# A change to a kernel

A Trainium2 kernel in Tile for eight cores. Each change is traced through the code before it is run; then its result is given, and at the end why.

## The inputs

From the reference program:

~~~python
kernel_name = 'mk_xattn_ffn_d1_seqx_r2_6e91ce'
~~~

The reference program's inputs, by name, type and shape, before any split over the cores:

~~~text
x: bfloat16 [8, 512, 1024]
ctx_2048: bfloat16 [8, 512, 1024]
L0_xattn_time_decay: bfloat16 [1024]
L0_xattn_time_first: bfloat16 [1024]
L0_ffn_w_up: bfloat16 [2048, 1024]
L0_ffn_w_down: bfloat16 [1024, 2048]
~~~

## The kernel

This version passes the check below.

~~~python
import numpy as np
from contextlib import ExitStack
from concourse import mybir, bass
from concourse.masks import make_identity
from concourse.libnrt import PhysicalAddress, get_dma_mask_from_physical, logical_to_physical_core_id
AF = mybir.ActivationFunctionType
OP = mybir.AluOpType
AX = mybir.AxisListType
ET = mybir.EngineType
BF, F32, F16 = mybir.dt.bfloat16, mybir.dt.float32, mybir.dt.float16
G = [list(range(8))]
MAGIC = 1536.0
CFG = dict(
    hh="PPPV", num="PPPP", evq1="VVVV", evq2=["VV"] * 4, s1=[2, 2, 2, 2], s2=[3, 3, 3, 3], eps=0.15,
    bn="VVVV", xb="VVVV", y="VVVV", ternA="VVVV", ternC="VPPP", ev="----", ex="----", nh=[2, 1, 1, 1],
    bias=dict(W=100.0, A0=100.0, A1=40.0, A2=20.0, A3=0.0, F0=45.0, F1=25.0, F2=5.0, F3=0.0),
    pri={},
)
def input_shard_spec():
    c = ("core_a", "core_b", "hbm")
    return {
        "x": (c, None, None),
        "ctx_2048": (c, None, None),
        "L0_ffn_w_up": (c, None),
        "L0_ffn_w_down": (None, c),
    }
def hadamard(n):
    h = np.ones((1, 1), np.float32)
    while h.shape[0] < n:
        h = np.block([[h, h], [h, -h]])
    return h
class VT:
    def __init__(self, plan, pool, name):
        self.plan, self.pool, self.name, self.i, self.users, self.acc = plan, pool, name, None, [], []
    def __call__(self):
        return self.plan.slots[self.pool][self.i]
class Op:
    __slots__ = ("n", "eng", "cost", "lat", "fn", "pre", "suc", "vts", "pri", "tail", "start", "fin", "name", "st")
class Plan:
    def __init__(self, cfg):
        self.ops, self.slots, self.nslots, self.cfg, self.stage = [], {}, {}, cfg, "W"
    def vt(self, pool, name):
        return VT(self, pool, name)
    def op(self, eng, cost, fn, r=(), w=(), lat=0.0, name=""):
        o = Op()
        o.n, o.eng, o.cost, o.lat, o.fn, o.pre, o.suc, o.vts, o.name, o.st = len(self.ops), eng, cost, lat, fn, set(), [], [], name, self.stage
        for items, wr in ((r, False), (w, True)):
            for it in items:
                v, lo, hi = it if isinstance(it, tuple) else (it, 0, 1 << 30)
                for (p, pw, plo, phi) in v.acc:
                    if (wr or pw) and plo < hi and lo < phi and p is not o:
                        o.pre.add(p)
                v.acc.append((o, wr, lo, hi))
                if v.pool is not None and v not in o.vts:
                    o.vts.append(v)
                    v.users.append(o)
        self.ops.append(o)
        return o
    def solve(self):
        cfg = self.cfg
        for o in self.ops:
            for p in o.pre:
                p.suc.append(o)
        for o in reversed(self.ops):
            o.tail = o.cost + o.lat + max((s.tail + 0.15 for s in o.suc), default=0.0)
            o.pri = o.tail + cfg["bias"][o.st] + cfg["pri"].get(o.name, 0.0)
        npre = {o: len(o.pre) for o in self.ops}
        est = {o: 0.0 for o in self.ops}
        ready = {o for o in self.ops if not npre[o]}
        free = {}
        slot_t = {p: [0.0] * n for p, n in self.nslots.items()}
        held = {p: [None] * n for p, n in self.nslots.items()}
        left = {}
        out = []
        run, warm = 0.0, False
        while ready:
            cand = []
            for o in ready:
                t = max(est[o], free.get(o.eng, 0.0))
                need = {}
                ok = True
                for v in o.vts:
                    if v.i is None:
                        need[v.pool] = need.get(v.pool, 0) + 1
                for p, k in need.items():
                    av = sorted(slot_t[p][i] for i in range(self.nslots[p]) if held[p][i] is None)
                    if len(av) < k:
                        ok = False
                        break
                    t = max(t, av[k - 1])
                if ok:
                    cand.append((t, o))
            if not cand:
                raise RuntimeError("no step can run: " + ", ".join(sorted(o.name for o in ready)))
            t0 = min(t for t, _ in cand)
            e0 = min((t, -o.pri, o.n, o.eng) for t, o in cand)[3]
            t, o = max(((t, o) for t, o in cand if o.eng == e0 and t <= t0 + cfg["eps"]), key=lambda c: (c[1].pri, -c[1].n))
            for v in o.vts:
                if v.i is None:
                    v.i = min((i for i in range(self.nslots[v.pool]) if held[v.pool][i] is None), key=lambda i: slot_t[v.pool][i])
                    held[v.pool][v.i] = v
                    left[v] = len(v.users)
                    slot_t[v.pool][v.i] = 0.0
            cost = o.cost
            if o.eng == "PE":
                if t - free.get("PE", -9.0) > (1.7 if warm else 1.0):
                    run, warm = t, False
                warm = warm or t - run >= 3.4
                cost *= (1.234 if t > 40 else 1.0) if warm else 2.0
            o.start, o.fin = t, t + cost
            free[o.eng] = o.fin
            for v in o.vts:
                slot_t[v.pool][v.i] = max(slot_t[v.pool][v.i], o.fin + o.lat + 0.2)
                left[v] -= 1
                if not left[v]:
                    held[v.pool][v.i] = None
            ready.discard(o)
            out.append(o)
            for s in o.suc:
                if s.eng == o.eng:
                    lat = 0.0 if s.eng == "PE" else 0.1
                else:
                    lat = 0.22
                est[s] = max(est[s], o.fin + o.lat + lat)
                npre[s] -= 1
                if not npre[s]:
                    ready.add(s)
        assert len(out) == len(self.ops)
        self.order = sorted(out, key=lambda o: (o.start, o.n))
        self.span = max(o.fin + o.lat for o in out)
        return self.span
def kernel(tc, ins, outs):
    build(tc, ins, outs, CFG)
def build(tc, ins, outs, cfg, dry=False):
    P = Plan(cfg)
    op, vt = P.op, P.vt
    nc = tc.nc if not dry else None
    if not dry:
        V, S, Pl, T = nc.vector, nc.scalar, nc.gpsimd, nc.tensor
        out = outs[0]
        x_d, v_d = ins["x"][0], ins["ctx_2048"][0]
        wu_d, wd_d = ins["L0_ffn_w_up"], ins["L0_ffn_w_down"]
        td_d, tf_d = ins["L0_xattn_time_decay"], ins["L0_xattn_time_first"]
    P.nslots = dict(T=4, A=4, S=16, L=9, X=8, Q=2, R=3)
    ctx = ExitStack()
    t_ = {}
    class Fixed:
        def __init__(self, name):
            self.name = name
        def __call__(self):
            return t_[self.name]
    if not dry:
        cp = ctx.enter_context(tc.tile_pool(name="const", bufs=1))
        pp = ctx.enter_context(tc.tile_pool(name="psum", bufs=1, space=bass.MemoryType.PSUM))
        mk = lambda shape, dt, name: cp.tile(shape, dt, name=name)
        P.slots = dict(
            T=[pp.tile([128, 1024], BF, name=f"T{i}") for i in range(4)],
            A=[pp.tile([128, 512], F32, name=f"A{i}") for i in range(4)],
            S=[mk([128, 1024], BF, f"S{i}") for i in range(P.nslots["S"])],
            L=[mk([128, 2048], BF, f"L{i}") for i in range(P.nslots["L"])],
            X=[mk([128, 1040], BF, f"X{i}") for i in range(8)],
            Q=[mk([128, 1024], F16, f"Q{i}") for i in range(2)],
            R=[mk([128, 512], F16, f"R{i}") for i in range(P.nslots["R"])],
        )
    def fixed(name, shape, dt):
        v = VT(P, None, name)
        if not dry:
            t_[name] = mk(shape, dt, name)
        v.__class__ = FV
        return v
    class FV(VT):
        def __call__(self):
            return t_[self.name]
    b3 = lambda ap: ap.rearrange("p (b t) -> p b t", t=128)
    x3 = lambda ap: ap.rearrange("p (b t) -> p b t", t=130)
    P.stage = "W"
    xt = fixed("xt", [128, 4, 1024], BF)
    vtt = fixed("vt", [128, 4, 1024], BF)
    td, tf = fixed("td", [128, 8], BF), fixed("tf", [128, 8], BF)
    h16 = fixed("h16", [128, 128], BF)
    idb, idh = fixed("idb", [128, 128], BF), fixed("idh", [128, 128], F16)
    ones32 = fixed("ones32", [128, 128], F32)
    cst = fixed("cst", [128, 8], F32)
    HB = fixed("HB", [128, 4, 512], BF)
    dec, uu, upos = fixed("dec", [128, 8], F32), fixed("uu", [128, 8], F32), fixed("upos", [128, 8], F32)
    DEC = fixed("DEC", [128, 1040], F32)
    sm, sme = fixed("sm", [128, 4], F32), fixed("sme", [128, 8, 4], F32)
    tot, tot2 = fixed("tot", [128, 4], F32), fixed("tot2", [128, 2], F32)
    ws, winv = fixed("ws", [128, 2], F32), fixed("winv", [128, 2], F32)
    junk = fixed("junk", [128, 2048], BF)
    ev = [[fixed(f"ev{m}{h}", [128, 8, 1024], BF) for h in range(2)] for m in range(2)]
    big = fixed("big", [128, 8, 1024], BF)
    MAG, LNB, EPS, L32, NMG = (lambda: t_["cst"][:, 0:1]), (lambda: t_["cst"][:, 1:2]), (lambda: t_["cst"][:, 2:3]), (lambda: t_["cst"][:, 3:4]), (lambda: t_["cst"][:, 4:5])
    wur, wdr = vt("L", "wur"), vt("L", "wdr")
    dl = {}
    def load(v, cost, fn, name, w=None, r=()):
        dl[name] = op("D", cost, fn, r=r, w=[w or v], lat=2.0, name=name)
    def xload(j, which):
        src = (x_d if which == "x" else v_d).rearrange("(n p) c -> p n c", p=128)
        ins_ = nc.sync.dma_start(out=(xt if which == "x" else vtt)()[:, j, :], in_=src[:, j, :])
        if j >= 2:
            tc.add_manual_dep(ins_.ins, t_["tot_inst"].ins.name, mybir.DependencyInfo(mybir.DependencyClass.Sync, mybir.DependencyReason.DATA), reason="after the sums")
    op("P", 0.1, lambda: S.preload_act_table_set("natural_log_exp_and_others"), name="tab")
    load(wur, 1.56, lambda: nc.sync.dma_start(out=wur()[:].rearrange("p (n c) -> p n c", n=2), in_=wu_d.rearrange("(n p) c -> p n c", p=128)), "wur")
    load(wdr, 1.59, lambda: nc.scalar.dma_start(out=wdr()[:].rearrange("p (n c) -> p n c", n=8), in_=wd_d.rearrange("(n p) c -> p n c", p=128)), "wdr")
    load(None, 0.8, lambda: xload(0, "x"), "x0", w=(xt, 0, 1))
    load(h16, 0.1, lambda: nc.scalar.dma_start(out=h16()[:], in_=nc.inline_tensor(hadamard(128).astype(mybir.dt.np(BF)), name="hadamard128")[:]), "h16")
    def small_load(v, src):
        with nc.allow_non_contiguous_dma(reason="2 KB per-channel vectors"):
            nc.scalar.dma_start(out=v()[:], in_=src.rearrange("(b p) -> p b", p=128))
    load(td, 0.45, lambda: small_load(td, td_d), "td")
    load(tf, 0.45, lambda: small_load(tf, tf_d), "tf")
    load(None, 0.8, lambda: xload(0, "v"), "v0", w=(vtt, 0, 1))
    load(None, 0.8, lambda: xload(1, "x"), "x1", w=(xt, 1, 2))
    load(None, 0.8, lambda: xload(1, "v"), "v1", w=(vtt, 1, 2))
    def consts():
        for i, c in enumerate((MAGIC, 30 * np.log(2.0), 1e-5, -np.log(32.0), -MAGIC)):
            Pl.memset(cst()[:, i:i + 1], float(c))
    op("P", 0.3, consts, w=[cst], name="cst")
    op("P", 0.6, lambda: make_identity(nc, idb()[:]), w=[idb], name="idb")
    op("P", 0.25, lambda: Pl.tensor_copy(idh()[:], idb()[:]), r=[idb], w=[idh], name="idh")
    op("P", 0.15, lambda: Pl.memset(ones32()[:], 1.0), w=[ones32], name="ones")
    def zero_pads():
        for t in P.slots["X"]:
            Pl.memset(x3(t[:])[:, :, 0:2], 0.0)
        for t in P.slots["Q"]:
            Pl.memset(t[:, 0:2], MAGIC)
        Pl.memset(x3(DEC()[:])[:, :, 0:2], 0.0)
    pads = vt(None, "pads")
    pads.__class__ = FV
    op("P", 0.6, zero_pads, w=[pads, (DEC, 0, 1)], name="pads")
    h4 = hadamard(4)
    def mkHB(i):
        for j in range(4):
            Pl.tensor_scalar(HB()[:, i, j * 128:(j + 1) * 128], h16()[:], float(h4[j, i]), 0.0, OP.mult, OP.add)
    P.stage = "A0"
    for i in range(4):
        op("P", 1.05, lambda i=i: mkHB(i), r=[h16], w=[(HB, i, i + 1)], name=f"HB{i}")
    def mkdec():
        S.activation(dec()[:], td()[:], AF.Exp)
        S.activation(dec()[:], dec()[:], AF.Exp, scale=-1.0)
    op("S", 0.45, mkdec, r=[td], w=[dec], name="dec")
    op("V", 0.07, lambda: V.tensor_copy(uu()[:], tf()[:]), r=[tf], w=[uu], name="uu")
    op("V", 0.07, lambda: V.tensor_scalar(upos()[:], uu()[:], 0.0, None, OP.max), r=[uu], w=[upos], name="upos")
    op("P", 1.3, lambda: Pl.tensor_copy(x3(DEC()[:])[:, :, 2:130], dec()[:].unsqueeze(2).to_broadcast([128, 8, 128])), r=[dec], w=[(DEC, 1, 2)], name="DEC")
    P.stage = "W"
    st = {}
    def ents():
        st["wcm"] = tc.collective(replica_groups=G, shared_outs=[sme()[:]] + [e()[:] for m in ev for e in m], sems=5, stream="w")
        st["w"] = st["wcm"].__enter__()
    op("S", 1.85, lambda: S.activation(junk()[:], wur()[:], AF.Abs, accum_out=sm()[:, 0:1]), r=[wur], w=[(sm, 0, 1), junk], name="abs0")
    op("S", 0.95, lambda: S.activation(junk()[:, 0:1024], wdr()[:, 0:1024], AF.Abs, accum_out=sm()[:, 1:2]), r=[wdr], w=[(sm, 1, 2), junk], name="abs1")
    op("V", 1.13, lambda: V.tensor_reduce(sm()[:, 2:3], wdr()[:, 1024:2048], AX.X, OP.add, apply_absolute_value=True), r=[wdr], w=[(sm, 2, 3)], name="abs2")
    def send_s():
        cc = st["w"]
        inc = cc.remote_dma_broadcast_einops(sme()[:], sm()[:], remote_sem=cc.sems[4], repeat="R p f -> S p R f")
        cc.wait_inc(cc.sems[4], inc, acquire=[sme()[:]])
    went = vt(None, "went")
    went.__class__ = FV
    smz = op("P", 0.05, lambda: Pl.memset(sm()[:, 3:4], 0.0), w=[(sm, 3, 4)], name="smz")
    op("P", 0.3, ents, w=[went], name="went")
    op("P", 0.3, send_s, r=[sm, went], w=[sme], lat=2.6, name="send_s")
    def dotot():
        t_["tot_inst"] = V.tensor_reduce(tot()[:], sme()[:].rearrange("p r t -> p t r"), AX.X, OP.add)
    op("V", 0.1, dotot, r=[sme], w=[tot], name="tot")
    for j in (2, 3):
        load(None, 0.8, lambda j=j: xload(j, "x"), f"x{j}", w=(xt, j, j + 1), r=[tot])
        load(None, 0.8, lambda j=j: xload(j, "v"), f"v{j}", w=(vtt, j, j + 1), r=[tot])
    pst = vt("T", "pst")
    op("PE", 0.45, lambda: T.matmul(pst()[:, 0:8].bitcast(F32), ones32()[:], tot()[:], start=True, stop=True), r=[tot, ones32], w=[pst], name="pst")
    def dows():
        k = 1.0 / (2048 * 1024)
        ps = pst()[:, 0:8].bitcast(F32)
        V.tensor_copy(tot2()[:, 0:1], ps[:, 0:1])
        V.tensor_reduce(tot2()[:, 1:2], ps[:, 1:3], AX.X, OP.add)
        V.tensor_scalar(ws()[:], tot2()[:], k, 1e-5, OP.mult, OP.max)
        V.reciprocal(winv()[:], ws()[:])
    op("V", 0.6, dows, r=[pst], w=[ws, winv, tot2], name="ws")
    raws = {}
    for m in range(2):
        for h in range(2):
            pt = raws[m, h] = vt("A", f"wT{m}{h}")
            def tr(m=m, h=h, pt=pt):
                d = pt()[:].bitcast(BF)
                for cb in range(8):
                    if m == 0:
                        src = wur()[:, h * 1024 + cb * 128: h * 1024 + (cb + 1) * 128]
                    else:
                        src = wdr()[:, cb * 256 + h * 128: cb * 256 + (h + 1) * 128]
                    T.transpose(d[:, cb * 128:(cb + 1) * 128], src, idb()[:])
            op("PE", 0.43, tr, r=[(wur, wdr)[m], idb], w=[pt], name=f"wtr{m}{h}")
    for m in range(2):
        for h in range(2):
            pt, q, snd = raws[m, h], vt("S", f"wq{m}{h}"), vt("S", f"snd{m}{h}")
            te, tc_ = cfg["ternA"][m * 2 + h], cfg["ternC"][m * 2 + h]
            def tern(i, pt=pt, q=q, snd=snd, m=m, te=te, tc_=tc_):
                qa, raw = q()[:].bitcast(F16), pt()[:].bitcast(BF)
                if i == 0 and te == "S":
                    S.activation(qa, raw, AF.Identity, scale=winv()[:, m:m + 1], bias=MAG())
                elif i == 0:
                    V.tensor_scalar(qa, raw, winv()[:, m:m + 1], MAGIC, OP.mult, OP.add)
                elif i == 1:
                    V.tensor_scalar(qa, qa, MAGIC + 1, MAGIC - 1, OP.min, OP.max)
                else:
                    (Pl if tc_ == "P" else V).tensor_scalar(snd()[:], qa, 1.0, -MAGIC, OP.mult, OP.add)
            op(te, 1.2 if te == "S" else 0.42, lambda tern=tern: tern(0), r=[pt, winv, cst], w=[q], name=f"ternA{m}{h}")
            op("V", 0.36, lambda tern=tern: tern(1), r=[q], w=[q], name=f"ternB{m}{h}")
            op(tc_, 1.15 if tc_ == "P" else 0.36, lambda tern=tern: tern(2), r=[q], w=[snd], name=f"ternC{m}{h}")
            def send(m=m, h=h, snd=snd):
                cc = st["w"]
                s = cc.sems[m * 2 + h]
                e = ev[m][h]()[:]
                inc = cc.remote_dma_broadcast_einops(e, snd()[:], remote_sem=s, repeat="R p f -> S p R f")
                cc.wait_inc(s, inc, acquire=[e])
                if (m, h) == (1, 1):
                    st["wcm"].__exit__(None, None, None)
            tok = vt(None, f"tk{m}{h}")
            tok.__class__ = FV
            op("P", 0.15, send, r=[snd, went], w=[tok, went], name=f"wsend{m}{h}")
            op("D", 5.85, lambda: None, r=[tok, snd], w=[ev[m][h]], lat=2.2, name=f"wdma{m}{h}")
    P_, M_ = {}, {}
    x1_ = {}
    q1_, z1_ = {}, {}
    def small(name, n=1):
        return fixed(name, [128, n], F32)
    def tr8(dst, src, ident, dt=None):
        def f():
            d = dst()[:]
            if dt is not None:
                d = d.bitcast(dt)
            s = src()
            for b in range(8):
                T.transpose(d[:, b * 128:(b + 1) * 128], s[:, b * 128:(b + 1) * 128], ident()[:])
        return f
    def A(j):
        P.stage = f"A{j}"
        xj, vj = (xt, j, j + 1), (vtt, j, j + 1)
        stt, mv, rs = small(f"st{j}", 12), small(f"mv{j}", 2), small(f"rs{j}")
        if cfg["bn"][j] == "V":
            for h in range(2):
                op("V", 0.6, lambda h=h: V.bn_stats(stt()[:, h * 6:(h + 1) * 6], xt()[:, j, h * 512:(h + 1) * 512]), r=[xj], w=[(stt, h, h + 1)], name=f"bn{j}")
            op("V", 0.15, lambda: V.bn_aggr(mv()[:], stt()[:].rearrange("p (h s) -> p h s", h=2)), r=[stt], w=[mv], name=f"ag{j}")
        else:
            op("S", 1.15, lambda: S.activation(junk()[:, 0:1024], xt()[:, j, :], AF.Copy, scale=-1.0 / 1024, accum_out=stt()[:, 0:1]), r=[xj], w=[(stt, 0, 1)], name=f"bn{j}")
            op("S", 1.2, lambda: S.activation(junk()[:, 0:1024], xt()[:, j, :], AF.Square, bias=stt()[:, 0:1], accum_out=stt()[:, 1:2]), r=[xj, (stt, 0, 1)], w=[(stt, 1, 2)], name=f"bs{j}")
            op("V", 0.08, lambda: V.tensor_scalar(mv()[:, 0:1], stt()[:, 0:1], -1.0, None, OP.mult), r=[(stt, 0, 1)], w=[(mv, 0, 1)], name=f"ag{j}")
            op("V", 0.08, lambda: V.tensor_scalar(mv()[:, 1:2], stt()[:, 1:2], 1.0 / 1024, None, OP.mult), r=[(stt, 1, 2)], w=[(mv, 1, 2)], name=f"ah{j}")
        op("S", 0.2, lambda: S.activation(rs()[:], mv()[:, 1:2], AF.Ln, bias=EPS()), r=[mv, cst], w=[rs], name=f"rsl{j}")
        op("S", 0.2, lambda: S.activation(rs()[:], rs()[:], AF.Exp, scale=-0.5), r=[rs], w=[rs], name=f"rse{j}")
        k = vt("S", f"k{j}")
        op("V", 0.36, lambda: V.tensor_scalar(k()[:].bitcast(F16), xt()[:, j, :], mv()[:, 0:1], rs()[:], OP.subtract, OP.mult), r=[xj, mv, rs], w=[k], name=f"k{j}")
        kT = vt("T", f"kT{j}")
        op("PE", 0.43, tr8(kT, lambda: k()[:].bitcast(F16), idh, F16), r=[k, idh], w=[kT], name=f"kT{j}")
        M, nb1, nb2 = small(f"M{j}", 8), small(f"nb1{j}", 8), small(f"nb2{j}", 8)
        op("V", 1.15, lambda: V.tensor_reduce(M()[:], b3(kT()[:].bitcast(F16)), AX.X, OP.max), r=[kT], w=[M], name=f"M{j}")
        if j:
            Mp = M_[j - 1]
            al = small(f"al{j}", 8)
            op("V", 0.08, lambda: V.tensor_tensor(M()[:], M()[:], Mp()[:], OP.max), r=[M, Mp], w=[M], name=f"Mm{j}")
            op("V", 0.08, lambda: V.tensor_tensor(al()[:], Mp()[:], M()[:], OP.subtract), r=[M, Mp], w=[al], name=f"al{j}")
            op("S", 0.2, lambda: S.activation(al()[:], al()[:], AF.Exp), r=[al], w=[al], name=f"ale{j}")
        M_[j] = M
        op("V", 0.08, lambda: V.scalar_tensor_tensor(nb1()[:], M()[:], -1.0, upos()[:], OP.mult, OP.subtract), r=[M, upos], w=[nb1], name=f"nb1{j}")
        op("V", 0.08, lambda: V.tensor_tensor(nb2()[:], nb1()[:], uu()[:], OP.add), r=[nb1, uu], w=[nb2], name=f"nb2{j}")
        NH = cfg["nh"][j]
        nb = 8 // NH
        E1, E2 = vt("X", f"E1{j}"), vt("S", f"E2{j}")
        EV1, EV2 = vt("X", f"EV1{j}"), vt("S", f"EV2{j}")
        PD, PS = vt("X", f"PD{j}"), vt("X", f"PS{j}")
        ld, rd = vt("L", f"ld{j}"), vt("S", f"rd{j}")
        vT, xT, x1T = vt("T", f"vT{j}"), vt("T", f"xT{j}"), vt("S", f"x1T{j}")
        op("PE", 0.43, tr8(vT, lambda: vtt()[:, j, :], idb), r=[vj, idb], w=[vT], name=f"vT{j}")
        def evac(src, eng, name):
            if eng == "-":
                return src
            dst = vt("S", name)
            if eng == "S":
                op("S", 0.95, lambda: S.copy(dst()[:], src()[:]), r=[src], w=[dst], name=name)
            else:
                op("V", 0.36, lambda: V.tensor_copy(dst()[:], src()[:]), r=[src], w=[dst], name=name)
            return dst
        vT = evac(vT, cfg["ev"][j], f"vTs{j}")
        P_[j] = (PD, PS)
        tt = 1024 // NH
        cv, cp_, ca = 0.08 + tt / 1900.0, 0.1 + tt * 1.95e-3, 0.1 + tt / 1200.0
        for q in range(0, 8, 4):
            def e1(q=q):
                for b in range(q, q + 4):
                    S.activation(x3(E1()[:])[:, b, 2:130], kT()[:, b * 128:(b + 1) * 128].bitcast(F16), AF.Exp, bias=nb1()[:, b:b + 1])
            op("S", 1.0, e1, r=[kT, nb1, pads], w=[(E1, 100 + q, 104 + q)], name=f"E1{j}")
        for q in range(0, 8, 4):
            def e2(q=q):
                for b in range(q, q + 4):
                    S.activation(E2()[:, b * 128:(b + 1) * 128], kT()[:, b * 128:(b + 1) * 128].bitcast(F16), AF.Exp, bias=nb2()[:, b:b + 1])
            op("S", 1.0, e2, r=[kT, nb2], w=[(E2, q, q + 4)], name=f"E2{j}")
        if j:
            PDp, PSp = P_[j - 1]
            op("V", 0.09, lambda: V.tensor_tensor(x3(E1()[:])[:, :, 1], x3(PDp()[:])[:, :, 128], al()[:], OP.mult), r=[PDp, al], w=[(E1, 0, 8)], name=f"cD{j}")
            op("V", 0.09, lambda: V.tensor_tensor(x3(EV1()[:])[:, :, 1], x3(PSp()[:])[:, :, 128], al()[:], OP.mult), r=[PSp, al], w=[(EV1, 0, 8)], name=f"cS{j}")
        else:
            op("V", 0.07, lambda: V.memset(x3(E1()[:])[:, :, 1], 0.0), w=[(E1, 0, 8)], name="cD0")
            op("V", 0.07, lambda: V.memset(x3(EV1()[:])[:, :, 1], 0.0), w=[(EV1, 0, 8)], name="cS0")
        def scan(o, i, lo):
            a, z = lo * 130, (lo + nb) * 130
            V.tensor_tensor_scan(o()[:, a:z - 1], DEC()[:, a + 1:z], i()[:, a + 1:z], 0.0, OP.mult, OP.add)
        for lo in range(0, 8, nb):
            hi = lo + nb
            B, t_s = slice(lo, hi), slice(lo * 128, hi * 128)
            i1, i2 = (E1, 100 + lo, 100 + hi), (EV1, 100 + lo, 100 + hi)
            c1, c2 = (E1, lo, hi), (EV1, lo, hi)
            e2_, v2_ = (E2, lo, hi), (EV2, lo, hi)
            d_, s_ = (PD, lo, hi), (PS, lo, hi)
            op("V", cv, lambda B=B: V.tensor_tensor(x3(EV1()[:])[:, B, 2:130], x3(E1()[:])[:, B, 2:130], b3(vT()[:])[:, B, :], OP.mult), r=[i1, vT, pads], w=[i2], name=f"EV1{j}")
            op("V", 0.1 + tt * 2.1e-3, lambda lo=lo: scan(PD, E1, lo), r=[i1, c1, DEC], w=[d_], name=f"scD{j}")
            op("V", 0.1 + tt * 2.1e-3, lambda lo=lo: scan(PS, EV1, lo), r=[i2, c2, DEC], w=[s_], name=f"scS{j}")
            if j == 0:
                op("V", 0.07, lambda B=B: V.tensor_copy(x3(PD()[:])[:, B, 0], x3(E1()[:])[:, B, 2]), r=[i1], w=[d_], name="fD")
                op("V", 0.07, lambda B=B: V.tensor_copy(x3(PS()[:])[:, B, 0], x3(EV1()[:])[:, B, 2]), r=[i2], w=[s_], name="fS")
            op("V", cv, lambda t_s=t_s: V.tensor_tensor(EV2()[:, t_s], E2()[:, t_s], vT()[:, t_s], OP.mult), r=[e2_, vT], w=[v2_], name=f"EV2{j}")
            op("P", cp_, lambda B=B: Pl.tensor_tensor(b3(E2()[:])[:, B, :], x3(PD()[:])[:, B, 0:128], b3(E2()[:])[:, B, :], OP.add), r=[d_, e2_], w=[e2_], name=f"den{j}")
            ne = cfg["num"][j]
            op(ne, cp_ if ne == "P" else cv, lambda B=B, ne=ne: (Pl if ne == "P" else V).tensor_tensor(b3(EV2()[:])[:, B, :], x3(PS()[:])[:, B, 0:128], b3(EV2()[:])[:, B, :], OP.add), r=[s_, v2_], w=[v2_], name=f"num{j}")
            t2 = slice(lo * 256, hi * 256)
            op("S", ca, lambda t_s=t_s, t2=t2: S.activation(ld()[:, t2].bitcast(F32), E2()[:, t_s], AF.Ln, scale=float(2.0 ** 30)), r=[e2_], w=[(ld, lo, hi)], name=f"ld{j}")
            op("S", ca, lambda t_s=t_s, t2=t2: S.activation(rd()[:, t_s], ld()[:, t2].bitcast(F32), AF.Exp, scale=-1.0, bias=LNB()), r=[(ld, lo, hi), cst], w=[(rd, lo, hi)], name=f"rd{j}")
            ye = cfg["y"][j]
            op(ye, cp_ if ye == "P" else cv, lambda t_s=t_s, ye=ye: (Pl if ye == "P" else V).tensor_tensor(EV2()[:, t_s], EV2()[:, t_s], rd()[:, t_s], OP.mult), r=[v2_, (rd, lo, hi)], w=[v2_], name=f"y{j}")
        op("PE", 0.43, tr8(xT, lambda: xt()[:, j, :], idb), r=[xj, idb] + ([(rd, 8 - nb, 8)] if cfg["ex"][j] == "-" else []), w=[xT], name=f"xT{j}")
        xT = evac(xT, cfg["ex"][j], f"xTs{j}")
        for lo in range(0, 8, nb):
            t_s = slice(lo * 128, (lo + nb) * 128)
            op("V", cv, lambda t_s=t_s: V.tensor_tensor(x1T()[:, t_s], EV2()[:, t_s], xT()[:, t_s], OP.add), r=[(EV2, lo, lo + nb), xT], w=[(x1T, lo, lo + nb)], name=f"x1T{j}")
        x1p, x1 = vt("T", f"x1p{j}"), vt("S", f"x1{j}")
        op("PE", 0.43, tr8(x1p, lambda: x1T()[:], idb), r=[x1T, idb], w=[x1p], name=f"x1p{j}")
        op("S", 0.95, lambda: S.copy(x1()[:], x1p()[:]), r=[x1p], w=[x1], name=f"x1{j}")
        x1_[j] = x1
        xb = vt("S", f"xb{j}")
        xe = cfg["xb"][j]
        XE, xcost = (lambda: Pl if xe == "P" else V), 1.1 if xe == "P" else 0.34
        op(xe, xcost, lambda: XE().tensor_tensor(xb()[:, 0:512], x1T()[:, 0:512], x1T()[:, 512:1024], OP.add), r=[x1T], w=[(xb, 0, 1)], name=f"xb{j}")
        op(xe, xcost, lambda: XE().tensor_tensor(xb()[:, 512:1024], x1T()[:, 0:512], x1T()[:, 512:1024], OP.subtract), r=[x1T], w=[(xb, 1, 2)], name=f"xb{j}")
        am, ss = small(f"am{j}", 2), small(f"ss{j}", 2)
        gs = [vt("A", f"g{j}{h}") for h in range(2)]
        s1 = cfg["s1"][j]
        two = s1 >= 2
        if two:
            xc = vt("S", f"xc{j}")
            q4 = lambda v: v()[:].rearrange("p (a b n) -> p a b n", a=2, b=2)
            op("V", 0.34, lambda: V.tensor_tensor(q4(xc)[:, :, 0, :], q4(xb)[:, :, 0, :], q4(xb)[:, :, 1, :], OP.add), r=[xb], w=[(xc, 0, 1)], name=f"xc{j}")
            op("V", 0.34, lambda: V.tensor_tensor(q4(xc)[:, :, 1, :], q4(xb)[:, :, 0, :], q4(xb)[:, :, 1, :], OP.subtract), r=[xb], w=[(xc, 1, 2)], name=f"xc{j}")
        if s1 == 3:
            xd, xc2 = vt("S", f"xd{j}"), xc
            q8 = lambda v: v()[:].rearrange("p (a b n) -> p a b n", a=4, b=2)
            op("V", 0.34, lambda: V.tensor_tensor(q8(xd)[:, :, 0, :], q8(xc2)[:, :, 0, :], q8(xc2)[:, :, 1, :], OP.add), r=[xc2], w=[(xd, 0, 1)], name=f"xd{j}")
            op("V", 0.34, lambda: V.tensor_tensor(q8(xd)[:, :, 1, :], q8(xc2)[:, :, 0, :], q8(xc2)[:, :, 1, :], OP.subtract), r=[xc2], w=[(xd, 1, 2)], name=f"xd{j}")
            xc = xd
        def gmm(h):
            if s1 == 3:
                for i in range(4):
                    n = h * 4 + i
                    T.matmul(gs[h]()[:, i * 128:(i + 1) * 128], xc()[:, n * 128:(n + 1) * 128], HB()[:, 0, 0:128], start=True, stop=True)
            elif two:
                for g in range(2):
                    for i in range(2):
                        n = h * 4 + g * 2 + i
                        T.matmul(gs[h]()[:, g * 256:(g + 1) * 256], xc()[:, n * 128:(n + 1) * 128], HB()[:, i, 0:256], start=(i == 0), stop=(i == 1))
            else:
                for i in range(4):
                    T.matmul(gs[h]()[:], xb()[:, (h * 4 + i) * 128:(h * 4 + i + 1) * 128], HB()[:, i, :], start=(i == 0), stop=(i == 3))
        for h in range(2):
            lo = 1 - h
            op("PE", (0, 0.86, 0.43, 0.22)[s1], lambda h=h: gmm(h), r=[xc if two else (xb, h, h + 1), HB], w=[gs[h]], name=f"g{j}")
            op("S", 0.6, lambda h=h, lo=lo: S.activation(junk()[:, lo:512], gs[h]()[:, lo:512], AF.Square, accum_out=ss()[:, h:h + 1]), r=[gs[h]], w=[(ss, h, h + 1)], name=f"sq{j}")
            op("V", 0.6, lambda h=h, lo=lo: V.tensor_reduce(am()[:, h:h + 1], gs[h]()[:, lo:512], AX.X, OP.max, apply_absolute_value=True), r=[gs[h]], w=[(am, h, h + 1)], name=f"am{j}")
        amx, var, r2, t1, it, qs, z1, K = (small(f"{n}{j}") for n in ("amx", "var", "r2", "t1", "it", "qs", "z1", "K"))
        op("V", 0.08, lambda: V.tensor_tensor(var()[:], ss()[:, 0:1], ss()[:, 1:2], OP.add), r=[ss], w=[var], name=f"var{j}")
        op("S", 0.2, lambda: S.activation(r2()[:], var()[:], AF.Ln, scale=float(2.0 ** -20), bias=EPS()), r=[var, cst], w=[r2], name=f"r2l{j}")
        op("S", 0.2, lambda: S.activation(r2()[:], r2()[:], AF.Exp, scale=-0.5, bias=L32()), r=[r2, cst], w=[r2], name=f"r2e{j}")
        op("V", 0.08, lambda: V.tensor_tensor(amx()[:], am()[:, 0:1], am()[:, 1:2], OP.max), r=[am], w=[amx], name=f"amx{j}")
        op("V", 0.08, lambda: V.tensor_scalar(t1()[:], amx()[:], r2()[:], 1e-5, OP.mult, OP.max), r=[amx, r2], w=[t1], name=f"t1{j}")
        op("V", 0.08, lambda: V.reciprocal(it()[:], t1()[:]), r=[t1], w=[it], name=f"it{j}")
        op("V", 0.08, lambda: V.tensor_scalar(qs()[:], it()[:], r2()[:], 127.0, OP.mult, OP.mult), r=[it, r2], w=[qs], name=f"qs{j}")
        op("V", 0.08, lambda: V.tensor_scalar(z1()[:], t1()[:], ws()[:, 0:1], 1.0 / 127, OP.mult, OP.mult), r=[t1, ws], w=[z1], name=f"z1{j}")
        op("V", 0.08, lambda: V.scalar_tensor_tensor(K()[:], z1()[:], float(64.0 / np.sqrt(2048.0)), z1()[:], OP.mult, OP.mult), r=[z1], w=[K], name=f"K{j}")
        q16 = vt("Q", f"q16{j}")
        for h in range(2):
            lo = 1 - h
            op("S", 0.62, lambda h=h, lo=lo: S.activation(q16()[:, h * 512 + lo:(h + 1) * 512], gs[h]()[:, lo:512], AF.Identity, scale=qs()[:], bias=MAG()), r=[gs[h], qs, cst, pads], w=[(q16, h, h + 1)], name=f"q16{j}")
        qT, q1 = vt("T", f"qT{j}"), vt("S", f"q1{j}")
        op("PE", 0.43, tr8(qT, lambda: q16()[:], idh, F16), r=[q16, idh], w=[qT], name=f"qT{j}")
        if cfg["evq1"][j] == "V":
            op("V", 0.36, lambda: V.tensor_scalar(q1()[:], qT()[:].bitcast(F16), -MAGIC, None, OP.add), r=[qT], w=[q1], name=f"q1{j}")
        else:
            op("S", 1.0, lambda: S.activation(q1()[:], qT()[:].bitcast(F16), AF.Identity, bias=NMG()), r=[qT, cst], w=[q1], name=f"q1{j}")
        q1_[j], z1_[j] = q1, K
    ov = None if dry else out.rearrange("r (n p) c -> p r n c", p=128)
    def F(j):
        P.stage = f"F{j}"
        q1, K, x1 = q1_[j], z1_[j], x1_[j]
        hh, hA = vt("L", f"hh{j}"), vt("L", f"hA{j}")
        def bf(dst, src, lo, n):
            a, b = slice(lo * 128, (lo + n) * 128), slice((lo + n) * 128, (lo + 2 * n) * 128)
            c = 0.07 + n * 128 / 1920.0
            op("V", c, lambda: V.tensor_tensor(dst()[:, a], src()[:, a], src()[:, b], OP.add), r=[(src, lo, lo + 2 * n)], w=[(dst, lo, lo + n)], name=f"bf{j}")
            op("V", c, lambda: V.tensor_tensor(dst()[:, b], src()[:, a], src()[:, b], OP.subtract), r=[(src, lo, lo + 2 * n)], w=[(dst, lo + n, lo + 2 * n)], name=f"bf{j}")
        s2 = cfg["s2"][j]
        def bf4(dst, src, lo, n=2):
            c = 0.07 + 4 * 128 / 1920.0
            s = lambda v: v()[:, lo * 128:(lo + 8) * 128].rearrange("p (a b t) -> p a b t", a=n, b=2)
            op("V", c, lambda: V.tensor_tensor(s(dst)[:, :, 0, :], s(src)[:, :, 0, :], s(src)[:, :, 1, :], OP.add), r=[(src, lo, lo + 8)], w=[(dst, lo, lo + 8)], name=f"bg{j}")
            op("V", c, lambda: V.tensor_tensor(s(dst)[:, :, 1, :], s(src)[:, :, 0, :], s(src)[:, :, 1, :], OP.subtract), r=[(src, lo, lo + 8)], w=[(dst, lo, lo + 8)], name=f"bg{j}")
        for half in range(2):
            e = ev[0][half]
            for q in range(2):
                acc, r = vt("A", f"up{j}{half}{q}"), vt("R", f"r{j}{half}{q}")
                for f in range(4):
                    def up(f=f, q=q, acc=acc, e=e):
                        for cb in range(8):
                            T.matmul(acc()[:, f * 128:(f + 1) * 128], e()[:, q * 4 + f, cb * 128:(cb + 1) * 128], q1()[:, cb * 128:(cb + 1) * 128], start=(cb == 0), stop=(cb == 7))
                    op("PE", 0.43, up, r=[e, q1], w=[(acc, f, f + 1)], name=f"up{j}")
                op("S", 0.5, lambda acc=acc, r=r: S.activation(r()[:], acc()[:], AF.Relu, scale=0.125), r=[acc], w=[r], name=f"re{j}")
                pos = half * 8 + q * 4
                eng, c = ("P", 1.1) if cfg["hh"][j] == "P" else ("V", 0.34)
                op(eng, c, lambda r=r, pos=pos, eng=eng: (Pl if eng == "P" else V).tensor_tensor(hh()[:, pos * 128:(pos + 4) * 128], r()[:], r()[:], OP.mult), r=[r], w=[(hh, pos, pos + 4)], name=f"hh{j}")
            bf(hA, hh, half * 8, 4)
            if s2 >= 3:
                bf4(hh, hA, half * 8)
            if s2 == 4:
                bf4(hA, hh, half * 8, 4)
        if s2 == 4:
            bf(hh, hA, 0, 8)
            hz = hh
        elif s2 == 3:
            bf(hA, hh, 0, 8)
            hz = hA
        else:
            bf(hh, hA, 0, 8)
            hz = hh
        q2 = vt("L", f"q2{j}")
        tq, itq, qs2, dq = (small(f"{n}{j}") for n in ("tq", "itq", "qs2", "dq"))
        q2T = [vt("S", f"q2T{j}{i}") for i in range(2)]
        for gr in range(4):
            acc = vt("A", f"fw{j}{gr}")
            if s2 == 4:
                def fw(gr=gr, acc=acc):
                    for i in range(4):
                        n = gr * 4 + i
                        T.matmul(acc()[:, i * 128:(i + 1) * 128], hz()[:, n * 128:(n + 1) * 128], HB()[:, 0, 0:128], start=True, stop=True)
                op("PE", 0.22, fw, r=[(hz, gr * 4, gr * 4 + 4), HB], w=[acc], name=f"fw{j}")
            elif s2 == 3:
                def fw(gr=gr, acc=acc):
                    for g in range(2):
                        for i in range(2):
                            T.matmul(acc()[:, g * 256:(g + 1) * 256], hz()[:, (gr * 4 + g * 2 + i) * 128:(gr * 4 + g * 2 + i + 1) * 128], HB()[:, i, 0:256], start=(i == 0), stop=(i == 1))
                op("PE", 0.43, fw, r=[(hz, gr * 4, gr * 4 + 4), HB], w=[acc], name=f"fw{j}")
            else:
                def fw(gr=gr, acc=acc):
                    for i in range(4):
                        T.matmul(acc()[:], hz()[:, (gr * 4 + i) * 128:(gr * 4 + i + 1) * 128], HB()[:, i, :], start=(i == 0), stop=(i == 3))
                op("PE", 0.86, fw, r=[(hz, gr * 4, gr * 4 + 4), HB], w=[acc], name=f"fw{j}")
            if gr == 0:
                op("V", 0.12, lambda acc=acc: V.tensor_scalar(tq()[:], acc()[:, 0:1], K()[:], 1e-5, OP.mult, OP.max), r=[acc, K], w=[tq], name=f"tq{j}")
                op("V", 0.08, lambda: V.reciprocal(itq()[:], tq()[:]), r=[tq], w=[itq], name=f"itq{j}")
                op("V", 0.08, lambda: V.tensor_scalar(qs2()[:], itq()[:], K()[:], 127.0, OP.mult, OP.mult), r=[itq, K], w=[qs2], name=f"qs2{j}")
                op("V", 0.08, lambda: V.tensor_scalar(dq()[:], tq()[:], ws()[:, 1:2], 1.0 / 127, OP.mult, OP.mult), r=[tq, ws], w=[dq], name=f"dq{j}")
            op("S", 0.62, lambda gr=gr, acc=acc: S.activation(q2()[:, gr * 512:(gr + 1) * 512].bitcast(F16), acc()[:], AF.Identity, scale=qs2()[:], bias=MAG()), r=[acc, qs2, cst], w=[(q2, gr, gr + 1)], name=f"q2{j}")
            if gr % 2 == 1:
                h = gr // 2
                pT = vt("T", f"q2p{j}{h}")
                op("PE", 0.43, tr8(pT, lambda h=h: q2()[:, h * 1024:(h + 1) * 1024].bitcast(F16), idh, F16), r=[(q2, 2 * h, 2 * h + 2), idh], w=[pT], name=f"q2p{j}")
                if cfg["evq2"][j][h] == "V":
                    op("V", 0.36, lambda h=h, pT=pT: V.tensor_scalar(q2T[h]()[:], pT()[:].bitcast(F16), -MAGIC, None, OP.add), r=[pT], w=[q2T[h]], name=f"q2T{j}")
                else:
                    op("S", 1.0, lambda h=h, pT=pT: S.activation(q2T[h]()[:], pT()[:].bitcast(F16), AF.Identity, bias=NMG()), r=[pT, cst], w=[q2T[h]], name=f"q2T{j}")
        yo = vt("S", f"yo{j}")
        accs = [vt("A", f"dn{j}{h}") for h in range(2)]
        last = j == 3
        def dn(hf, acc, lo, n):
            for fb in range(hf[1], hf[1] + 4):
                T.matmul(acc()[:, lo % 512:lo % 512 + n], q2T[hf[0]]()[:, fb * 128:(fb + 1) * 128], ev[1][hf[0]]()[:, fb, lo:lo + n], start=(hf == (0, 0) and fb == 0), stop=(hf == (1, 4) and fb == 7))
        for lo, n, acc in ((0, 512, accs[0]), (512, 256, accs[1]), (768, 256, vt("A", "dn3x"))) if last else ((0, 512, accs[0]), (512, 512, accs[1])):
            for hf in ((0, 0), (0, 4), (1, 0), (1, 4)):
                op("PE", 0.86 * n / 512, lambda hf=hf, acc=acc, lo=lo, n=n: dn(hf, acc, lo, n), r=[q2T[hf[0]], ev[1][hf[0]]], w=[acc], name=f"dn{j}")
            op("V", 0.12 + n / 960.0, lambda acc=acc, lo=lo, n=n: V.scalar_tensor_tensor(yo()[:, lo:lo + n], acc()[:, lo % 512:lo % 512 + n], dq()[:], x1()[:, lo:lo + n], OP.mult, OP.add), r=[acc, dq, x1], w=[(yo, lo, lo + n)], name=f"yo{j}")
        def share():
            b = big()[:]
            with tc.collective(replica_groups=G, shared_outs=[b], sems=1, stream="o") as cc:
                inc = cc.remote_dma_broadcast_einops(b, yo()[:], remote_sem=cc.sems[0], repeat="R p f -> S p R f")
                cc.wait_inc(cc.sems[0], inc, acquire=[b])
            nc.sync.dma_start(out=ov[:, :, j, :], in_=b)
        t1, t2 = vt(None, "a"), vt(None, "b")
        if not last:
            op("P", 0.3, share, r=[yo], w=[big, t1], name=f"share{j}")
            op("D", 5.85, lambda: None, r=[yo, t1], w=[big], lat=2.3, name=f"odma{j}")
            op("D", 6.3, lambda: None, r=[big], w=[], lat=2.0, name=f"ost{j}")
        else:
            P.last_yo = yo
            op("D", 2.9, lambda: None, r=[(yo, 0, 512)], w=[], lat=1.5, name="tail0")
            op("D", 1.4, lambda: None, r=[(yo, 512, 768)], w=[], lat=1.5, name="tail1")
            op("D", 1.4, lambda: None, r=[yo], w=[], lat=7.0, name="tail2")
    for j in range(4):
        A(j)
        if j:
            F(j - 1)
    F(3)
    P.solve()
    if dry:
        return P
    with tc.manual_schedule(engines={ET.PE, ET.Activation, ET.DVE, ET.Pool}):
        for o in P.order:
            o.fn()
    yo = P.last_yo()
    parts = ((0, 512), (512, 768), (768, 1024))
    with tc.collective(replica_groups=G, shared_outs=[big()[:]], sems=3, stream="p") as cc:
        for arm in tc.SwitchCoreId([ET.Pool, ET.SP], n=128):
            r = arm.logical % 8
            base = arm.logical - r
            phys = [logical_to_physical_core_id(base + k, arm.node_id_4, trn_type="TRN2") for k in range(8)]
            if r != 0:
                pa = PhysicalAddress.from_phys(phys[0], node_id=arm.node_id_4)
                mask = get_dma_mask_from_physical(arm.pa.phys, phys[0])
                for i, (lo, hi) in enumerate(parts):
                    cc.remote_dma(big()[:, r, lo:hi], yo[:, lo:hi], remote_sem=cc.sems[i], pid=pa.pnc, routing_id=pa.rid, dma_engine_mask=mask)
            else:
                cc.wait_entry_barrier(synchronizes=[big()[:]])
                inc = sum(bin(get_dma_mask_from_physical(phys[k], phys[0])).count("1") for k in range(1, 8))
                for i, (lo, hi) in enumerate(parts):
                    cc.wait_inc(cc.sems[i], inc, acquire=[big()[:, 1:8, lo:hi]])
                    nc.sync.dma_start(out=ov[:, 0, 3, lo:hi], in_=yo[:, lo:hi])
                    nc.sync.dma_start(out=ov[:, 1:8, 3, lo:hi], in_=big()[:, 1:8, lo:hi])
    ctx.close()
~~~

## The check

Each version is built for the chip and then run in the instruction-level simulator with its race detector on. The run must end, and the outputs must be finite and agree with the reference within bounds. A version can fail by a data race, a semaphore race, a deadlock, NaN or inf, wrong values, a read of memory that it has not written, or a refusal by the build. The simulator fills memory that was never written with NaN and refuses most reads of bytes that still belong to an earlier tile. Tile gives a tile its slot at its first write; tiles of one tag take their slots in the order in which the code first writes them, while other ready work may be reordered; a deadlock over slots is found when the kernel is built.

## Change 1, to the kernel above

~~~diff
--- before.py
+++ after.py
@@ -11,10 +11,48 @@
 G = [list(range(8))]
 MAGIC = 1536.0
 CFG = dict(
-    hh="PPPV", num="PPPP", evq1="VVVV", evq2=["VV"] * 4, s1=[2, 2, 2, 2], s2=[3, 3, 3, 3], eps=0.15,
-    bn="VVVV", xb="VVVV", y="VVVV", ternA="VVVV", ternC="VPPP", ev="----", ex="----", nh=[2, 1, 1, 1],
-    bias=dict(W=100.0, A0=100.0, A1=40.0, A2=20.0, A3=0.0, F0=45.0, F1=25.0, F2=5.0, F3=0.0),
-    pri={},
+    hh='VPPP',
+    num='PPVV',
+    evq1='VVSV',
+    evq2=['VV', 'SV', 'VS', 'VS'],
+    s1=[2, 2, 3, 3],
+    s2=[3, 3, 3, 4],
+    eps=0.15,
+    bn='VVVV',
+    xb='PVPP',
+    y='PVPV',
+    ternA='VVSS',
+    ternC='PPPV',
+    ev='----',
+    ex='--V-',
+    nh=[2, 1, 1, 1],
+    bias={'W': 100.0, 'A0': 100.0, 'A1': 40.0, 'A2': 20.0, 'A3': 0.0, 'F0': 45.0, 'F1': 25.0, 'F2': 5.0, 'F3': 0.0},
+    pri=[
+        -185.1, -346.9, -298.4, 177, 230.8, -299.9, -215.1, -476.7, -38.2, -361.6, -369.6, -405.7, 420, -284.3, 68.2, 536.5, -40.1, -272, 217.5, -19.1, -374.5, 50.8, 177.9, 307.8,
+        38.3, 316.7, -209.8, -263.1, -528.6, 51.5, -359.4, -122.4, -881.5, 115, -94.1, 161.2, -257.7, 123.9, -433.8, 141.7, 21.4, 98.7, -490, 150.5, -581, -101.8, -136.3, -41.8,
+        -280.4, -96.3, 361.7, -281.8, -159.6, 295.2, -631.8, -162.9, -583.2, 275.6, 545.1, -299.9, 450.8, 489.2, 322.2, 558.7, 610.8, 381.4, -176.9, 346.6, 318.3, 204.6, 18.1, 651.7,
+        326.2, 10.2, 99.5, 883.7, 83.3, 583, -327.3, 391.2, 175.3, 274.5, 400.6, -45.9, 276.7, -506.4, 795.4, -1.5, 371.2, 362.1, 331.8, -162.2, 336, 102.8, 57, 165.2,
+        -155.3, 613.7, 67.3, -21.5, 290.9, 299.4, 543.7, 118.4, 398.9, 547.3, -44.6, 471.6, -298, 312.8, 730.8, 218.3, 673.3, -132.5, 219.6, -337.4, -188.8, 711.6, -50.6, 525,
+        -159.5, 368.9, 680.2, 361.4, 432.8, 735, -345.4, 216.5, 464.3, 449.1, -78.5, 639, 356.3, 432, 305.2, -18.3, 131.9, 600.2, 487.3, -90.9, -430.6, -22.3, 4, 333.9,
+        -412.8, 137.6, 242.2, 181.8, 351.6, -435.4, 47.8, 457.3, 297.2, 149.6, 170.4, -176.5, -120.7, -79.5, 437.7, 35.2, -26.2, 340.4, 232.1, 490, -43.2, -3.2, -527.5, -511.4,
+        476.1, -972.2, 301, 59, 267.7, -46.6, -75.4, -122.2, -5.3, -110.1, 335.4, -136.9, 384.7, -374.6, 481.5, 562.9, 575, 824, 479.4, -9.2, -91.8, 802.2, 181.9, 739.4,
+        947.3, 284, 224.1, -532, 136.1, -125, -16.6, 137.2, 503.5, 371.7, 144.4, 207.1, 473.6, 502.9, 164.3, 247.2, 834.4, 128, -132.7, 27.7, 94, 278.8, 487.6, 731,
+        92.4, 256.4, 875.6, 212.6, 211.5, 568.8, -516.8, 245, -49.8, 510.8, 414.8, 420.5, -337.3, 41.3, 206.1, 203.3, 270.4, 258.1, 129, 512.1, 129.3, 133, 75.4, 455.7,
+        74, 149.4, -11.9, 232.3, 318.1, 6.5, 198.8, 354.8, -114, 663, 457.1, -60.3, 693.2, -514.3, 335.9, -301.6, -4.9, 528.7, 250, 127, 313.7, -113.4, 8.1, 140.7,
+        374.2, -65, 145.8, 75.2, -241.6, 400.4, 459.7, 440.4, 98.2, -165, -322.2, -105.4, 223.2, 352.1, -272.4, 298.4, 193.1, 42.2, 381.6, 60.5, 101.1, 74, 232.9, 481.4,
+        191.7, 777.4, 688.4, 152.1, 115.3, -150.9, 634.8, 349.7, -46.7, 527.4, 0.1, -24, -97.4, 450.3, 596.5, 196, -534.7, 684.4, 96.6, 690.6, 67.9, -73, -117.2, 188,
+        211.7, 234.8, 121.1, 330.3, 48.8, 29, 200.3, 74, -265.8, 447, 410.1, 119.6, 259.2, 98.1, 174.4, 480.1, -139.5, -173.3, 354.2, 371.8, 126.8, -27.2, 383.8, 420.9,
+        -186.7, 279, -167.2, 236.4, -46.4, 82, -45.4, -700.3, 203.3, 221.7, 482.3, 156.3, -238.4, -22.2, -219.1, 390.2, 373.8, 217.5, -215.2, -220.7, 168, -78.9, 92.2, 378.8,
+        -438.4, 642, -93, 33.6, 245, 569.7, -106.8, -358.1, 279.7, -132.7, -306.6, -78.7, 418.9, 45.5, 265.4, -244.4, -42.8, -4.9, -8.4, 142.9, -31.8, 319.4, 362.2, 27.8,
+        -291.4, 179.1, 193.1, 270.8, 57.1, -334.6, -550.7, 190.3, 452.4, 520.4, 37.3, -71.7, 101.4, 85.5, -386.7, -13.2, 385.1, -102.9, 185.9, -129.6, 341.4, -41.5, -63.7, -338.6,
+        -297.8, -58, -92.5, 102.5, 55.1, 6.4, -304.5, -57.8, 215.3, -176.5, 77.4, 187.8, -154.6, 105.9, 7.6, 24.3, 767.6, -197.3, 97.1, -139.7, -25.5, 243.4, -207.2, 354.7,
+        73.5, 324.1, 159.6, 710.5, -422.3, 3.3, -165.9, -566, -50.8, 457, 86.7, -22, 361.8, -0, -126, 434.4, -7.3, 72.5, 52.2, -92.4, 7.8, 388.8, -203, 205.6,
+        -359.2, -548.6, -529.2, -32.9, 194.6, 348.4, 144.7, 437.1, 453.8, 85.9, 275.7, 6, 172.5, 32.7, 314, -93.4, -176.9, -435.8, 319.6, 97.6, 442.5, 181.1, 141.6, 784.1,
+        254.7, 213.2, 168.6, 74.6, 90.1, 184.3, 491.5, -168.8, -223.2, 941.2, 362.2, 442.9, 123.4, 93, 567.3, 680.5, 518.5, 604.2, 727.3, -306.4, 215.7, 435.8, 961.2, 34.5,
+        629.6, 491.1, 885.2, 336.4, 625.9, 557.9, 147.6, 238.9, 756.1, 500.4, 823.7, 614.2, 563.2, -375.5, 624.7, 681, 140.3, 722.5, 625.6, -144.6, 337.3, 142.6, 395, 640.1,
+        725.8, 362.8, 274.8, -115.2, 551.9, 398, -3.6, 141.8, 488.2, 256.5, 595.6, 290, 970.1, 121.1, 593.9, 296.8, 557.2, 615, 266.6, 352, 202.2, 324.4, 563.7, 589.4,
+        606.8, 117.9, 401.1, 559.5, 615.1, 249.6, 272.5, 111, 381.9,
+    ],
 )
 def input_shard_spec():
     c = ("core_a", "core_b", "hbm")
@@ -63,7 +101,7 @@
                 p.suc.append(o)
         for o in reversed(self.ops):
             o.tail = o.cost + o.lat + max((s.tail + 0.15 for s in o.suc), default=0.0)
-            o.pri = o.tail + cfg["bias"][o.st] + cfg["pri"].get(o.name, 0.0)
+            o.pri = cfg["pri"][o.n] if cfg["pri"] else o.tail + cfg["bias"][o.st]
         npre = {o: len(o.pre) for o in self.ops}
         est = {o: 0.0 for o in self.ops}
         ready = {o for o in self.ops if not npre[o]}
@@ -603,6 +641,8 @@
         if j:
             F(j - 1)
     F(3)
+    if dry == "graph":
+        return P
     P.solve()
     if dry:
         return P
~~~

### Trace

1. The diff, hunk by hunk.
 - CFG engine strings: `hh`, `num`, `xb`, `y` move steps between DVE and Pool on S, L, X and R slots. `ternA`, `ternC`, `evq1`, `evq2` move ternarising and evacuation steps. `ex` adds an S slot `xTs2`.
 - CFG structure: `s1=[2, 2, 3, 3]` turns on the `xd` stage in A(2) and A(3). `s2=[3, 3, 3, 4]` turns on a fourth butterfly in F(3).
 - `pri` becomes a flat list, and `o.pri` reads it by `o.n`.
 - `dry == "graph"` returns early.

2. Early return. The kernel calls `build(tc, ins, outs, CFG)` with `dry=False`, and `False == "graph"` is false. Nothing is altered for the device.

3. Is the list long enough for every `o.n`? It has 23 rows of 24 and one of 9, so 561 entries. Setup and weights: 23 ops through `DEC`, 3 abs, `smz`, `went`, `send_s`, `tot`, 4 loads, `pst`, `ws`, 4 `wtr` and 20 in the ternary loop, giving 60. A(0): 17 up to `cS`, 22 in two halves, 1 `xT`, 2 `x1T`, 2 `x1p`/`x1`, 2 `xb`, 2 `xc`, 6 in the g loop, 9 small, 2 `q16`, 2 `qT`/`q1`, giving 67. A(1) is 56, A(2) is 56+1+2=59, A(3) is 58. F(0..2) are 63 each, and F(3) is 54+15+3=72. The total is 60+240+261=561, which matches exactly, with no IndexError.

4. Can the new priorities break a dependence? `solve` makes an op ready only when `npre` reaches 0, and `pre` does not depend on `pri`. Slots are held until `left[v]` is 0. A priority changes order among ready ops only. The solver could in principle run out of slots and raise `no step can run`. Running 561 steps by hand is out of reach, so a small risk stays. The weight sends are chained by `went`, which each `wsend` both reads and writes, so `__exit__` still follows the last of them.

5. Engine legality. `xb` on Pool reads x1T and writes xb, both SBUF. `y` on Pool reads EV2 and rd, SBUF. `hh` on Pool reads R, SBUF. `ternC` reads q, SBUF. The Trainium skill's PSUM page bars GpSimd from PSUM, and none of these touches it. `ternA="S"` and `evq1="S"` read PSUM on ScalarE, which may read any dtype there, and write SBUF. `NMG` is memset in `consts`, and `cst` is in the read list. Legal.

6. `ex` at j=2. `tr8(xT, ...)` receives the PSUM VT as an argument, before `xT = evac(...)` rebinds the name. `evac` has its own `src` and `dst`. The later x1T lambda uses the rebound `xT`, the S copy, and the same object is in its read list. Correct.

7. `s2=4` at F(3). `bf(hA, hh, half*8, 4)` is block distance 4, `bf4(hh, hA, ...)` with n=2 is distance 2, `bf4(hA, hh, ..., 4)` is distance 1, and `bf(hh, hA, 0, 8)` is distance 8. All four bits of 16 blocks are covered. `hz = hh`, and `fw` multiplies each block by `HB[:, 0, 0:128]`, with `h4[0,0]=1`. `dst` and `src` are parameters of `bf`/`bf4`, so each lambda keeps its own pair. The four matmuls write 128 columns each of one bank with `start=True, stop=True`; nothing accumulates, so clearing the other bits does no harm. This closes, at the cost of one more bf16 rounding.

8. `s1=3` at A(2). The intended maths: xb has distance 4, xc distance 2, xd distance 1, then `gmm` uses H128 per block. That is sound. Do the lambdas name the intended buffers, though? `xc = vt("S", f"xc{j}")` is a local of `A`. The two xc ops are `lambda: V.tensor_tensor(q4(xc)[:, :, 0, :], q4(xb)...)` and its subtract twin. Neither binds `xc` as a default, so `xc` is looked up when `o.fn()` runs, after all of `A` has returned.

9. In the s1==3 branch: `xd, xc2 = vt("S", f"xd{j}"), xc`, then `xc = xd`. The cell `xc` now holds the xd VT. At emission the xc ops write the slot of `xd`, while their recorded write is the original xc VT. The xd ops read `q8(xc2)`, the original xc VT. Who writes that slot? Only the xc ops were meant to, and they go elsewhere. No other op of tile 2 names it. With s1=2 the name is never rebound, so A(0) and A(1) are unaffected.

10. Values at j=2, taking for illustration xc2 at S5 and xd at S9: the xc ops put xb's butterfly into S9. The xd ops then put S5's leftover sum and difference into S9, over it. `gmm` reads S9 and multiplies leftovers by H128. The x1 butterfly is lost. `ss`, `am`, `qs`, `q16` and `q1` all follow from this garbage. A(3) does the same.

11. Is S5 unwritten, hence NaN? `min(..., key=slot_t)` prefers untouched slots at 0.0, so all 16 are used before a reuse. Eight weight tiles plus about nine S tiles in each of A(0) and A(1) exceed 16, and they write all 1024 columns. The leftover is therefore very probably old finite data. An old `wq` tile holds f16 bits near 0x6600, which read as bf16 are about 1.5e23; squared that overflows, so inf is a possible variant, but such early tiles have most likely been reused.

12. Does the misdirected write race or get refused? S tiles are fixed bufs=1 tiles, and Tile tracks the real access patterns, so the accesses are ordered. The early write to xd's slot may also clobber a live tile held there before xd, which again gives wrong data and not a race.

13. Weighing. The rebinding of `xc` is certain on every schedule: the FFN of tiles 2 and 3 is computed from leftovers, while only the residual x1 stays right. Finite wrong values are the expected first failure; inf or an unwritten slot is less likely, and a solver dead end is a small risk.

Verdict before the run: it gives wrong values (chance of passing: 4 in 100).

### Result

The version produced NaN or inf.

~~~text
concourse.bass_interp.WorkerFailure: Worker process crashed during simulation: 1 (exit code 1), 2 (exit code 1), 3 (exit code 1), 4 (exit code 1), 5 (exit code 1), 6 (exit code 1), 7 (exit code 1), 8 (exit code 1)
Worker 1 raised bass_rust.NonfiniteError: dt.float32@A2_106_set:[[512, 128], [1, 512]]_acted has 63560 nonfinite elements, 96.98486328125%
(The other workers' errors are in this exception's `raised`, and on stderr.)
~~~

## Trying a fix

Steps 8 to 11 found this fault, with step 11's inf variant likely: 63560 of 65536 values nonfinite in an activation over 512 columns of PSUM tile `A2`, likely tile 2's squares. The repair must fix `xc` at creation in its two ops while `gmm` keeps `xd`.

~~~diff
--- before.py
+++ after.py
@@ -485,6 +485,6 @@
             xc = vt("S", f"xc{j}")
             q4 = lambda v: v()[:].rearrange("p (a b n) -> p a b n", a=2, b=2)
-            op("V", 0.34, lambda: V.tensor_tensor(q4(xc)[:, :, 0, :], q4(xb)[:, :, 0, :], q4(xb)[:, :, 1, :], OP.add), r=[xb], w=[(xc, 0, 1)], name=f"xc{j}")
-            op("V", 0.34, lambda: V.tensor_tensor(q4(xc)[:, :, 1, :], q4(xb)[:, :, 0, :], q4(xb)[:, :, 1, :], OP.subtract), r=[xb], w=[(xc, 1, 2)], name=f"xc{j}")
+            op("V", 0.34, lambda xc=xc: V.tensor_tensor(q4(xc)[:, :, 0, :], q4(xb)[:, :, 0, :], q4(xb)[:, :, 1, :], OP.add), r=[xb], w=[(xc, 0, 1)], name=f"xc{j}")
+            op("V", 0.34, lambda xc=xc: V.tensor_tensor(q4(xc)[:, :, 1, :], q4(xb)[:, :, 0, :], q4(xb)[:, :, 1, :], OP.subtract), r=[xb], w=[(xc, 1, 2)], name=f"xc{j}")
         if s1 == 3:
             xd, xc2 = vt("S", f"xd{j}"), xc
~~~

Both `xc` ops now write the slot that the plan recorded, the `xd` ops read it through `xc2`, and `gmm` reads `xd`. The op count stays 561, and costs, slots and order are unchanged, so the solver still ends. No space is added. What remains is a second fault hidden behind the nonfinite values, or the extra bf16 rounding of `xd` and of the fourth butterfly exceeding the bounds; both look small. Chance of passing: 88 in 100.

The patched version passed the check.

The run confirms that keeping `xc` on its own buffer in the two ops is enough; the patched version was not run on a chip. The patch cures the fault and gives up nothing of the change: no dependence is added and both `xd` stages stay. It does not confirm the try's "likely tile 2's squares", since the message names no op. The code shows no other place to mend.

## Why change 1 failed

A Python lambda looks up an enclosing name when it is called, and here `o.fn()` is called after `A` has returned. The rule comes from the code: a name that a deferred op uses must not be rebound to another object after the op is created and before it is called, or the op must bind it at creation. `gmm` looks up `xc` late too, but it is created after `xc = xd` and is meant to use `xd`. The base kernel was protected by `s1=[2, 2, 2, 2]`, which never reaches `xc = xd`.

A chip would be harmed too: the emitted instructions themselves use the wrong buffers, so the FFN of tiles 2 and 3 is garbage (not run).

The trace in hindsight. Step 11 misjudged the form of the failure. It computed that a leftover `wq` tile reads as "about 1.5e23; squared that overflows", then set it aside with "such early tiles have most likely been reused".

That assumed weight tiles are early. The ternary ops are ready-list ops, the flat `pri` now chooses among those that can start at about the same time, and a `wq` slot is freed once ternC ends. That all 16 slots have been used does not show that every `wq` content was overwritten. The printed clamp `MAGIC + 1, MAGIC - 1` and `AF.Square` after `gmm` showed that such a leftover can give inf before any output comparison. Which tile had left its data there is not shown by the run.

Step 13 inherited the error by ranking finite values first. Its claim that "only the residual x1 stays right" is also unsupported: by step 12 the misdirected write may clobber a live tile held before `xd` in its slot of the S pool, which holds `x1` too. The 561 count of step 3 recounts correctly. Step 4's solver dead end did not occur, since simulation was reached. Step 12's clobbering of a live tile is possible but not shown by the message; the patched version removes it, because the `xc` ops no longer write the slot of `xd`.

To carry over. When a configuration switch enables a branch that rebinds a local, check every deferred lambda that names it and was created before the rebinding. If a stale slot is then read, follow its possible bits under the new dtype through the arithmetic that comes next, here a square, before forecasting finite values.
